# A change to a kernel

A Trainium2 kernel in raw Bass. Each change is traced through the code before it is run; then its result is given, and at the end why.

## The inputs

From the reference program:

~~~python
kernel_name = 'mk_seq_preln_d2_jaxref_r4_fa5cc8'
~~~

The reference program's inputs, by name, type and shape:

~~~text
L0_attn_hidden_states: float32 [16, 512, 256]
L0_attn_w_q: float32 [256, 256]
L0_attn_w_k: float32 [256, 256]
L0_attn_w_v: float32 [256, 256]
L0_attn_w_o: float32 [256, 256]
L0_ffn_fast_b: float32 [16, 16]
L0_ffn_w_fc: float32 [1024, 256]
L0_ffn_w_proj: float32 [256, 1024]
L0_ffn_u: float32 [1024, 16]
L0_ffn_v: float32 [16, 256]
L0_ffn_gate: float32 []
L1_attn_qkv_w: float32 [768, 256]
L1_attn_qkv_b: float32 [768]
L1_attn_out_w: float32 [256, 256]
L1_attn_out_b: float32 [256]
L1_ffn_W_in: float32 [2040, 256]
L1_ffn_b_in: float32 [2040]
L1_ffn_W_out: float32 [256, 2040]
~~~

## The kernel

This version passes the check below. Parts that the changes do not touch are left out, as marked.

~~~python
import concourse.bass as bass
from concourse import mybir
from contextlib import ExitStack
import numpy as np
F32 = mybir.dt.float32
F16 = mybir.dt.float16
ACT = mybir.ActivationFunctionType
ALU = mybir.AluOpType
AX = mybir.AxisListType
P = 128
B, S, D = 16, 512, 256
T = S // P
KD = D // P
H = 16
HD = D // H
HH = P // HD
G = 4
NG = H // G
# ... lines 19 to 21 left out
M0 = F0 // P
# ... lines 23 to 37 left out
PAIR = 2
PAIRS = B // PAIR
PHASES = 8
ATT = {0: 0, 1: 1, 4: 2, 5: 3}
NATT = len(ATT)
UNITS = PAIR * M0
# ... lines 44 to 46 left out
def build(nc, t, out):
    ctx = ExitStack()
    with ctx:
# ... lines 50 to 61 left out
        wpt = sb("wpt", [P, M0, D], F16)
# ... lines 63 to 81 left out
        oT = sb("oT", [P, NG + 1, S])
# ... lines 83 to 115 left out
        raw_fc = oT[:, 0:NG, :].rearrange("p a s -> p (a s)").rearrange("p (k n) -> p k n", k=KD)
        raw_pr = vn[:].rearrange("p a t h d -> p (a t h d)")[:, 0:M0 * D].rearrange("p (k n) -> p k n", k=M0)
# ... lines 118 to 147 left out
        qk_sb = sem("qk_sb")
# ... lines 149 to 161 left out
        oT_sb = sem("oT_sb")
        nat_ps = sem("nat_ps")
        rden_sb = sem("rden_sb")
        attn_sb = sem("attn_sb")
# ... lines 166 to 176 left out
        sq_lo = sem("sq_lo")
# ... lines 178 to 180 left out
        sel_ps = sem("sel_ps")
        masked_sb = sem("masked_sb")
        mhi_sb = sem("mhi_sb")
        mlo_sb = sem("mlo_sb")
        y_out = [sem(f"y_out{q}") for q in range(PAIR)]
        block = ctx.enter_context(nc.Block())
        loads = [
            (raw_fc, t["wfcT"].rearrange("(k p) n -> p k n", p=P)),
            (raw_pr, t["wprT"].rearrange("(k p) n -> p k n", p=P)),
            (fbs, t["fast_b"]), (uTs, t["uT"]), (vs, t["v"]), (gate[:], t["gate"]),
            (idf[:], t["idf"]), (idb[:], t["idb"].bitcast(F16)),
            *((raw_attn[:, i], w.rearrange("(k p) n -> p k n", p=P)) for i, w in enumerate(
                (t["wq0"], t["wk0"], t["wv0"], t["wo0"], t["wqkvT"][:, 0:D], t["wqkvT"][:, D:2 * D], t["wqkvT"][:, 2 * D:3 * D], t["wo1T"]))),
            (raw_in, t["winT"].rearrange("(k p) n -> p k n", p=P)),
            (raw_out[0:INNER, :, 0, :], t["woutT"].rearrange("(a n) e -> n a e", n=NODES)[0:INNER]),
            (raw_out[0:LEAVES, :, 1, :], t["woutT"].rearrange("(a n) e -> n a e", n=NODES)[INNER:NODES]),
            (bqk[:], t["bqk"]), (bv[:], t["bv"]),
            (bin_[:], t["bin"].rearrange("p (a n) -> p a n", n=2)),
            (anc[:], t["anc"].bitcast(F16)), (bo[:], t["bo"]), (thr[:], t["thr"]),
        ]
        ALL_IN = 16 * (len(loads) - PAIR)
        w_parts = [(raw_attn[:, 4 * l + i], w[l][:, HI], w[l][:, LO]) for l in range(2) for i, w in enumerate((wq, wk, wv, wo))]
        w_parts += [
            (raw_in, *(win[:, p].rearrange("p k a n -> p k (a n)") for p in (HI, LO))),
            (raw_out[0:INNER, :, 0, :], wout[0:INNER, HI, :, 0, :], wout[0:INNER, LO, :, 0, :]),
            (raw_out[0:LEAVES, :, 1, :], wout[0:LEAVES, HI, :, 1, :], wout[0:LEAVES, LO, :, 1, :]),
# ... lines 207 to 218 stand in the diff
        NFFN = len(FFN)
        def group_at(ph, g):
            return NG if ph % 2 and g == 0 else g
        def nat_h(ph):
            return h2 if ph == 1 else h[:]
        row_bank = bank[7].bitcast(F16)[0:ROWS]
        def sel_at(a, leaf):
            return bank[leaf if a < TREES - 4 else 6 + leaf]
        @block.sync
        def _(sp):
            for dst, src in loads[:-PAIR]:
                sp.dma_start(dst, src).then_inc(w_in, 16)
            for q in range(PAIR):
                sp.dma_start(*loads[len(loads) - PAIR + q]).then_inc(y_out[q], 16)
            def load(q, wrap):
                sp.dma_start(x[q][:], t["x"][bass.ds(wrap * PAIR + q, 1)].rearrange("o (t p) d -> p (o t) d", p=P)).then_inc(x_in[q], 16)
            load(0, 0)
            load(1, 0)
            sp.wait_ge(w_lo, len(w_parts))
            for half in range(2):
                sp.dma_start(kst[half * HALF + MROW:half * HALF + KROWS].rearrange("p q a s -> p (q a) s"),
                             t["krows"].bitcast(F16).rearrange("r (a s) -> r a s", a=H)).then_inc(krows_in, 16)
            def stack_up(n, ai, c):
                hf, (dst, slots) = c // 2, ((qst, QPART), (kst, KPART))[c % 2]
                for part in (HI, LO):
                    sp.wait_ge((qk_hi, qk_lo)[part], n * 4 + (c + 1))
# ... lines 245 to 249 left out
            def rows_up(n, ai, g):
                sp.wait_ge(mrow_sb, n * NG + (g + 1))
# ... lines 252 to 254 left out
            def send(b, q):
                sp.wait_ge(x_upd, (b * PHASES + 6 + q) * 2 + 2)
                sp.dma_start(out[bass.ds(b * PAIR + q, 1)].rearrange("o (t p) d -> p (o t) d", p=P),
                             xs[q].rearrange("p a (b d) -> p (a b) d", b=2)).then_inc(y_out[q], 16)
            def replace(b, q):
                sp.wait_ge(ln_h, b * (PHASES * T) + (7 + q) * T)
# ... lines 261 to 267 left out
            for b in range(PAIRS):
                more = b + 1 < PAIRS
                for ai in range(NATT):
                    n = b * NATT + ai
# ... lines 272 to 280 left out
                    else:
                        for g in range(1, NG):
# ... lines 283 to 287 left out
                sp.wait_ge(pv_step, b * (NATT * H) + NATT * H)
                replace(b, 0)
                replace(b, 1)
                n4 = (b + 1) * NATT
# ... lines 292 to 302 left out
            for q in range(PAIR):
                sp.wait_ge(x_in[q], 16 * PAIRS)
                sp.wait_ge(stack[q], (16 * 4 * SLOTS) * (PAIRS * NATT))
            sp.wait_ge(mstack[0], 64 * PAIRS * NATT)
        @block.gpsimd
        def _(pool):
# ... lines 309 to 312 left out
            def rstd_of(b, ph):
                pool.wait_ge(ln_mv, (b * PHASES + NORM[ph]) * 7 + 7)
                nc.gpsimd.tensor_tensor(rstd[:], vpe[:], mhalf[:], ALU.pow).then_inc(ln_rstd, 1)
            def qk_low(n, c):
                pool.wait_ge(qk_sb, n * 4 + (c + 1))
                nc.gpsimd.tensor_tensor(parts[:, LO, c, :], qk[:, c % 2, :], parts[:, HI, c, :], ALU.subtract).then_inc(qk_lo, 1)
            def split_maxima(n, l, g):
                u, k = g % 2, n * (4 * NG) + 4 * g
# ... lines 321 to 329 left out
            def add_bias(b, q):
                pool.wait_ge(ln_h, b * (PHASES * T) + (NORM[4 + q] + 1) * T)
                nc.gpsimd.tensor_tensor(x[q][:], x[q][:], bo[:].rearrange("p (o d) -> p o d", o=1).to_broadcast([P, T, D]),
                                        ALU.add).then_inc(xb_done, 1)
            def square(b, c):
                pool.wait_ge(relu_rd, b * UNITS + (c + 1))
                nc.gpsimd.tensor_tensor(r2[:, c % 4, :], rr[:, c % 4, :], rr[:, c % 4, :], ALU.mult).then_inc(sq, 1)
            def square_low(b, c):
                pool.wait_ge(sq_hi, b * UNITS + (c + 1))
                nc.gpsimd.tensor_tensor(rlo[:, c % M0, :], r2[:, c % 4, :], rhi[:, c % M0, :], ALU.subtract).then_inc(sq_lo, 1)
# ... lines 340 to 343 left out
            def attention_even(b, ph):
                n, l = b * NATT + ATT[ph], ph // 4
                if l:
                    rstd_of(b, 5)
                split_maxima(n, l, 1)
                qk_low(n + 1, 0)
                split_maxima(n, l, 2)
                qk_low(n + 1, 1)
                split_maxima(n, l, 3)
                if l:
                    add_bias(b, 0)
                qk_low(n + 1, 2)
                split_maxima(n + 1, l, 0)
                qk_low(n + 1, 3)
            def attention_odd(b, ph):
                n, l = b * NATT + ATT[ph], ph // 4
                split_maxima(n, l, 1)
                split_maxima(n, l, 2)
                split_maxima(n, l, 3)
                if l:
                    add_bias(b, 1)
                rstd_of(b, ph + 1)
            def leaf_low(b, a):
                for leaf, rows in ((0, INNER), (1, LEAVES)):
                    pool.wait_ge(mhi_sb, b * (2 * TREES) + (2 * a + leaf + 1))
                    nc.gpsimd.tensor_tensor(mlo[0:rows, a % 2, leaf, :], masked[0:rows, a % 2, leaf, :],
                                            mhi[0:rows, a % 2, leaf, :], ALU.subtract).then_inc(mlo_sb, 1)
            rstd_of(0, 0)
            for c in range(4):
                qk_low(0, c)
            split_maxima(0, 0, 0)
            rstd_of(0, 1)
            for b in range(PAIRS):
                more = b + 1 < PAIRS
                attention_even(b, 0)
# ... lines 379 to 399 stand in the diff
                attention_odd(b, 5)
                n4 = (b + 1) * NATT
                for a in range(TREES):
                    if a == 5:
                        rstd_of(b, 7)
                    if more and a == 6:
                        rstd_of(b + 1, 0)
                    if more and a == 9:
                        qk_low(n4, 0)
                        qk_low(n4, 1)
                    if more and a == 10:
                        rstd_of(b + 1, 1)
                    if more and a == 11:
                        qk_low(n4, 2)
                        qk_low(n4, 3)
                    leaf_low(b, a)
                    if more and a == 14:
                        split_maxima(n4, 0, 0)
        @block.scalar
        def _(act):
            act.wait_ge(w_in, ALL_IN)
            nc.scalar.activation(wabs, raw_fc.rearrange("p k n -> p (k n)"), ACT.Abs).then_inc(abs_done, 1)
            act.wait_ge(mean_ps, 2)
            nc.scalar.activation(wabs, raw_pr.rearrange("p k n -> p (k n)"), ACT.Abs).then_inc(abs_done, 1)
            act.wait_ge(g1_ps, 2)
# ... lines 425 to 429 left out
            def hT_high(b, ph, k):
                act.wait_ge(hT_ps, (b * PHASES + NORM[ph]) * KD + (k + 1))
                nc.scalar.activation(hT[ph % 2][:, HI, k, :], bank[T_BANK[ph][k]], ACT.Copy).then_inc(hT_hi, 1)
            def qk_read(n, ph, c):
                l = ph // 4
                act.wait_ge(qk_ps, n * 4 + (c + 1))
                scale = (1.0 if c % 2 else QSCALE) / WS
                bias = bqk[:, c:c + 1] if l else 0.0
                src = bank[Q_BANK[ph][c]]
                nc.scalar.activation(parts[:, HI, c, :], src, ACT.Identity, scale=scale, bias=bias).then_inc(qk_hi, 1)
                if c >= 2:
                    act.wait_ge(qk_lo, n * 4 + (c - 1))
                nc.scalar.activation(qk[:, c % 2, :], src, ACT.Identity, scale=scale, bias=bias).then_inc(qk_sb, 1)
# ... lines 443 to 446 left out
            def row_read(n, g):
                act.wait_ge(mrow_ps, n * NG + (g + 1))
# ... lines 449 to 451 left out
            def out_read(n, ph, g):
                act.wait_ge(pv_step, n * H + (g + 1) * T)
                nc.scalar.activation(oT[:, group_at(ph, g), :], bank[6], ACT.Copy).then_inc(oT_sb, 1)
# ... lines 455 to 457 left out
            def exps(b, ph, s, hf):
                n, g = b * NATT + ATT[ph], s // G
# ... lines 460 to 465 left out
            def attention_even(b, ph):
                n, nxt = b * NATT + ATT[ph], ph + 1
                for s in range(H):
# ... lines 469 to 474 left out
                    if s == 0 and nxt == 1:
                        hT_high(b, nxt, 0)
                        hT_high(b, nxt, 1)
                    if s in (2, 3) and nxt == 1:
                        qk_read(n + 1, nxt, s - 2)
                    if s in (1, 2) and nxt == 5:
                        hT_high(b, nxt, s - 1)
                    if s in (3, 4) and nxt == 5:
                        qk_read(n + 1, nxt, s - 3)
                    if s in (7, 8) and nxt < 4:
                        values(n + 1, nxt, s - 7)
                    if s in (11, 12):
                        qk_read(n + 1, nxt, s - 9)
            def attention_odd(b, ph):
                n, nxt = b * NATT + ATT[ph], ph + 1
                for s in range(H):
                    exps(b, ph, s, 0)
                    if s == 3:
                        out_read(n - 1, ph - 1, NG - 1)
# ... lines 494 to 500 left out
                    if s == 14:
                        hT_high(b, nxt, 0)
                        hT_high(b, nxt, 1)
            def relu(b, c):
                act.wait_ge(fc_ps, b * UNITS + (c + 1))
                if c >= 4:
                    act.wait_ge(sq, b * UNITS + (c - 3))
                nc.scalar.activation(rr[:, c % 4, :], bank[2 + c % 2], ACT.Relu, scale=1.0 / WS).then_inc(relu_rd, 1)
            def square_high(b, c):
                act.wait_ge(sq, b * UNITS + (c + 1))
                nc.scalar.activation(rhi[:, c % M0, :], r2[:, c % 4, :], ACT.Copy).then_inc(sq_hi, 1)
            hT_high(0, 0, 0)
            hT_high(0, 0, 1)
            qk_read(0, 0, 0)
            qk_read(0, 0, 1)
            values(0, 0, 0)
            values(0, 0, 1)
            qk_read(0, 0, 2)
            qk_read(0, 0, 3)
            row_read(0, 0)
            for b in range(PAIRS):
                more = b + 1 < PAIRS
                attention_even(b, 0)
                attention_odd(b, 1)
                n1 = b * NATT + 1
                relu(b, 0)
                relu(b, 1)
                square_high(b, 0)
# ... lines 529 to 556 stand in the diff
                n3, n4 = b * NATT + 3, (b + 1) * NATT
                for a in range(TREES):
                    for leaf, rows in ((1, LEAVES), (0, INNER)):
                        if leaf:
                            act.wait_ge(lg_ps, b * (2 * TREES) + (2 * a + 2))
                            if a >= 2:
                                act.wait_ge(masked_sb, b * (2 * TREES) + 2 * (a - 1))
                        else:
                            act.wait_ge(dec_sb, b * TREES + (a + 1))
                        nc.scalar.activation(actv[0:rows, a % 2, leaf, :], bank[2 + leaf][0:rows], ACT.Silu, scale=1.0 / WS,
                                             bias=bin_[0:rows, a % PAR, leaf:leaf + 1]).then_inc(lg_act, 1)
                    if a == 1:
                        out_read(n3, 5, NG - 1)
                    if a == 3:
                        attn_high(n3, 5, 0)
                        attn_high(n3, 5, 1)
                    if a == 6:
                        hT_high(b, 7, 0)
                        hT_high(b, 7, 1)
                    if more and a == 8:
                        hT_high(b + 1, 0, 0)
                        hT_high(b + 1, 0, 1)
                    if more and a == 9:
                        qk_read(n4, 0, 0)
                        qk_read(n4, 0, 1)
                    if more and a == 10:
                        values(n4, 0, 0)
                        values(n4, 0, 1)
                    if more and a == 11:
                        qk_read(n4, 0, 2)
                        qk_read(n4, 0, 3)
# ... lines 588 to 593 left out
        def _(dve):
# ... lines 595 to 624 left out
            nc.vector.tensor_tensor(v3(tgt, M0, D), raw_pr, bc(hlf, M0, D), ALU.is_gt).then_inc(tern, 1)
            nc.vector.tensor_tensor(v3(tlt, M0, D), raw_pr, bc(nhl, M0, D), ALU.is_lt).then_inc(tern, 1)
            dve.wait_ge(tern, 15)
            nc.vector.tensor_tensor(wpt[:], v3(tgt, M0, D), v3(tlt, M0, D), ALU.subtract).then_inc(tern, 1)
# ... lines 629 to 645 left out
            def moments(b, ph):
                m = b * PHASES + NORM[ph]
                even, odd = stats[:, :, 0:3], stats[:, :, 3:6]
                dve.wait_ge(ln_stats, m * T + T)
                nc.vector.tensor_tensor(mean[:], even[:, :, 1], odd[:, :, 1], ALU.add).then_inc(ln_mv, 1)
                nc.vector.tensor_tensor(dif[:], even[:, :, 1], odd[:, :, 1], ALU.subtract).then_inc(ln_mv, 1)
                nc.vector.tensor_tensor(vpe[:], even[:, :, 2], odd[:, :, 2], ALU.add).then_inc(ln_mv, 1)
                dve.wait_ge(ln_mv, m * 7 + 3)
                nc.vector.tensor_scalar(mean[:], mean[:], 0.5, None, ALU.mult).then_inc(ln_mv, 1)
                nc.vector.tensor_tensor(dif[:], dif[:], dif[:], ALU.mult).then_inc(ln_mv, 1)
                nc.vector.tensor_scalar(vpe[:], vpe[:], 1.0 / D, EPS, ALU.mult, ALU.add).then_inc(ln_mv, 1)
                dve.wait_ge(ln_mv, m * 7 + 6)
                nc.vector.scalar_tensor_tensor(vpe[:], dif[:], 0.25, vpe[:], ALU.mult, ALU.add).then_inc(ln_mv, 1)
            def normalise(b, ph):
                dve.wait_ge(ln_rstd, b * PHASES + (NORM[ph] + 1))
                for tt in range(T):
                    nc.vector.tensor_scalar(h[:, tt, :], x[ph % 2][:, tt, :], mean[:, tt:tt + 1], rstd[:, tt:tt + 1],
                                            ALU.subtract, ALU.mult).then_inc(ln_h, 1)
            def hT_low(b, ph, k):
                dve.wait_ge(hT_hi, (b * PHASES + NORM[ph]) * KD + (k + 1))
                nc.vector.tensor_tensor(hT[ph % 2][:, LO, k, :], bank[T_BANK[ph][k]], hT[ph % 2][:, HI, k, :], ALU.subtract).then_inc(hT_lo, 1)
# ... lines 667 to 682 left out
            def natural(n, ph, tt):
                nat = bank[N_BANK[ph][tt]].rearrange("p (a c) -> p a c", c=2 * HD)
                dve.wait_ge(nat_ps, n * T + (tt + 1))
                nc.vector.reciprocal(rden[:, tt, :], nat[:, :, HD]).then_inc(rden_sb, 1)
                dve.wait_ge(rden_sb, n * T + (tt + 1))
                nc.vector.tensor_tensor(nat_h(ph)[:, tt, :].rearrange("p (a d) -> p a d", d=HD), nat[:, :, 0:HD],
                                        rden[:, tt, :].rearrange("p (a o) -> p a o", o=1).to_broadcast([P, H, HD]),
                                        ALU.mult).then_inc(attn_sb, 1)
# ... lines 691 to 693 left out
            def attn_residual(b, ph, half):
                q = ph % 2
                dve.wait_ge(proj_ps, (b * NATT + ATT[ph]) * 2 + (half + 1))
                if ph // 4 == 1:
                    dve.wait_ge(xb_done, b * PAIR + (q + 1))
                nc.vector.scalar_tensor_tensor(halves(q)[:, half, :], bank[P_BANK[ph][half]], 1.0 / WS, halves(q)[:, half, :],
                                               ALU.mult, ALU.add).then_inc(x_upd, 1)
            def stats_after(b, ph, half):
                q = ph % 2
                dve.wait_ge(x_upd, (b * PHASES + DONE[ph]) * 2 + (half + 1))
                stats_of(q, 2 * half)
                stats_of(q, 2 * half + 1)
            def ffn_scale(b, q):
                for half in range(2):
                    dve.wait_ge(acc_ps, (b * NFFN + q) * 2 + (half + 1))
                    nc.vector.tensor_tensor(scaled[:, half, :], bank[4 + half], sclb[:].rearrange("p a d -> p (a d)"), ALU.mult).then_inc(scl_mul, 1)
# ... lines 710 to 715 left out
            def square_low(b, c):
                dve.wait_ge(sq_hi, b * UNITS + (c + 1))
                nc.vector.tensor_tensor(rlo[:, c % M0, :], r2[:, c % 4, :], rhi[:, c % M0, :], ALU.subtract).then_inc(sq_lo, 1)
            def attention_even(b, ph):
                n, l, nxt = b * NATT + ATT[ph], ph // 4, ph + 1
                for s in range(H):
                    ahead = (n, l, s + LEAD) if s + LEAD < H else (n + 1, l, s + LEAD - H)
                    maxima(*ahead, (0, 1))
                    if s == 0 and l:
                        stats_after(b, 3, 0)
                        stats_after(b, 3, 1)
                    if s == 1 and l:
                        normalise(b, 5)
                    if s == 1 and not l:
                        hT_low(b, nxt, 0)
                    if s in (2, 3) and l:
                        hT_low(b, nxt, s - 2)
# ... lines 733 to 735 left out
                    if s == 1 and not l:
                        hT_low(b, nxt, 1)
                    if s == 0 and l:
                        moments(b, 5)
            def attention_odd(b, ph):
                n, l, nxt = b * NATT + ATT[ph], ph // 4, ph + 1
                for s in range(H):
                    if s + LEAD < H:
                        maxima(n, l, s + LEAD, (0, 1))
                    if s in (4, 5):
                        natural(n - 1, ph - 1, s - 4)
                    if s in (7, 8):
                        natural(n - 1, ph - 1, s - 5)
                    if s in (9, 10):
                        attn_low(n - 1, ph - 1, s - 9)
                    if s in (11, 12):
                        attn_residual(b, ph - 1, s - 11)
                        stats_after(b, ph - 1, s - 11)
                    if s == 12:
                        moments(b, nxt)
                        normalise(b, nxt)
                    if s == 15:
                        hT_low(b, nxt, 0)
                        hT_low(b, nxt, 1)
                    if s + LEAD < H:
                        maxima(n, l, s + LEAD, (2, 3))
            arrived(0, 0)
            moments(0, 0)
            normalise(0, 0)
            hT_low(0, 0, 0)
            hT_low(0, 0, 1)
            for e in range(LEAD):
                maxima(0, 0, e, range(T))
            arrived(0, 1)
            moments(0, 1)
            normalise(0, 1)
            for b in range(PAIRS):
                more = b + 1 < PAIRS
                attention_even(b, 0)
                attention_odd(b, 1)
# ... lines 776 to 805 stand in the diff
                for i, (e, tt) in enumerate(lead):
                    if i == len(lead) - 1:
                        ffn_scale(b, 1)
                    maxima(n2, 1, e, (tt, tt + 1))
                attention_even(b, 4)
                attention_odd(b, 5)
                n3, n4 = b * NATT + 3, (b + 1) * NATT
                def lead_tiles(i):
                    e, tt = lead[i]
                    maxima(n4, 0, e, (tt, tt + 1))
                for a in range(TREES):
                    dve.wait_ge(lg_ps, b * (2 * TREES) + (2 * a + 1))
                    if a >= 2:
                        dve.wait_ge(sel_ps, b * (2 * TREES) + 2 * (a - 1))
                    nc.vector.tensor_scalar(dec[0:INNER, a % 2, :], bank[2][0:INNER], binw[0:INNER, a % PAR, 0:1], 0.0,
                                            ALU.add, ALU.is_gt).then_inc(dec_sb, 1)
                    if a == 2:
                        for tt in range(T):
                            natural(n3, 5, tt)
                    if a == 3:
                        attn_low(n3, 5, 0)
                        attn_low(n3, 5, 1)
                    if a == 4:
                        attn_residual(b, 5, 0)
                        stats_after(b, 5, 0)
                        attn_residual(b, 5, 1)
                        stats_after(b, 5, 1)
                    if a == 5:
                        moments(b, 7)
                        normalise(b, 7)
                    if a == 6:
                        hT_low(b, 7, 0)
                        hT_low(b, 7, 1)
                    if more and a == 6:
                        arrived(b + 1, 0)
                        moments(b + 1, 0)
                    if more and a == 7:
                        normalise(b + 1, 0)
                    if more and a == 8:
                        hT_low(b + 1, 0, 0)
                        hT_low(b + 1, 0, 1)
                    if a == 9:
                        tree_residual(b, 0)
                    if more and a == 10:
                        arrived(b + 1, 1)
                        moments(b + 1, 1)
                    if more and a == 12:
                        lead_tiles(0)
                    if more and a > 12:
                        lead_tiles(2 + 3 * (a - 13))
                        lead_tiles(3 + 3 * (a - 13))
# ... lines 857 to 864 left out
                    if more and a == 10:
                        normalise(b + 1, 1)
                    if more and a >= 12:
                        lead_tiles(1 + 3 * (a - 12))
                if more:
                    lead_tiles(11)
                tree_residual(b, 1)
                if more:
                    lead_tiles(12)
                    lead_tiles(13)
        @block.tensor
        def _(pe):
# ... lines 877 to 885 left out
            for k in range(M0):
                i = mm(bank[2][:, 0:D], onesp, wabs[:, k * D:(k + 1) * D], start=k == 0, stop=k == M0 - 1)
# ... lines 888 to 911 left out
            def transposed(b, ph, k):
                m = b * PHASES + NORM[ph]
                pe.wait_ge(ln_h, m * T + T)
                for tt in range(T):
                    i = nc.tensor.transpose(bank[T_BANK[ph][k]][:, tt * P:(tt + 1) * P], h[:, tt, k * P:(k + 1) * P], idf[:])
                i.then_inc(hT_ps, 1)
            def hT_read(b, ph, k):
                pe.wait_ge(hT_hi, (b * PHASES + NORM[ph]) * KD + (k + 1))
                pe.wait_ge(hT_lo, (b * PHASES + NORM[ph]) * KD + (k + 1))
# ... lines 921 to 945 left out
            def maxima_rows(n, g):
                pe.wait_ge(msplit, n * (4 * NG) + 4 * (g + 1))
                for tt in range(T):
                    i = nc.tensor.transpose(row_bank[:, tt * P:(tt + 1) * P], npart[:, g % 2, tt, :], idb[:])
                i.then_inc(mrow_ps, 1)
# ... lines 951 to 955 left out
            def weighted(n, ai, g, kt, halves=(0, 1)):
                if 0 in halves:
                    if kt == 0 and not (ai == 0 and g == 0):
                        pe.wait_ge(oT_sb, n * NG + g)
# ... lines 960 to 968 left out
            def natural(n, ph, tt):
                for g in range(NG):
                    i = nc.tensor.transpose(bank[N_BANK[ph][tt]][:, g * P:(g + 1) * P], oT[:, group_at(ph, g), tt * P:(tt + 1) * P], idf[:])
                i.then_inc(nat_ps, 1)
# ... lines 973 to 993 left out
            def attention_even(b, ph):
                ai, nxt = ATT[ph], ph + 1
                n = b * NATT + ai
                for s in range(H):
# ... lines 998 to 1003 left out
                    if s == G and nxt == 1:
                        pe.wait_ge(qk_sb, (n + 1) * 4 + 1)
# ... lines 1006 to 1013 left out
                    if s == 1 and nxt == 1:
                        hT_read(b, nxt, 0)
                        maxima_rows(n, 1)
                    if s == 2 and nxt == 1:
                        hT_read(b, nxt, 1)
                        qk_unit(n + 1, nxt, 0)
                    if s == 3 and nxt == 1:
                        pe.wait_ge(mrow_sb, n * NG + 2)
                        qk_unit(n + 1, nxt, 1)
                    if s == 1 and nxt == 5:
                        maxima_rows(n, 1)
                        transposed(b, nxt, 0)
                    if s == 2 and nxt == 5:
                        pe.wait_ge(mrow_sb, n * NG + 2)
                        transposed(b, nxt, 1)
                    if s == 3 and nxt == 5:
                        hT_read(b, nxt, 0)
                        hT_read(b, nxt, 1)
                        qk_unit(n + 1, nxt, 0)
                    if s == 4 and nxt == 5:
                        pe.wait_ge(qk_sb, (n + 1) * 4 + 1)
                        qk_unit(n + 1, nxt, 1)
                    if s == 5:
                        pe.wait_ge(qk_sb, (n + 1) * 4 + 2)
                        maxima_rows(n, 2)
                    if s == 6:
                        pe.wait_ge(mrow_sb, n * NG + 3)
# ... lines 1041 to 1046 left out
                    if s == 9:
                        pe.wait_ge(v_sb, (n + 1) * 2 + 2)
                        maxima_rows(n, 3)
                    if s == 10:
                        pe.wait_ge(mrow_sb, n * NG + 4)
# ... lines 1052 to 1054 left out
                    if s == 12:
                        pe.wait_ge(qk_sb, (n + 1) * 4 + 3)
                        qk_unit(n + 1, nxt, 3)
                    if s == 13:
                        pe.wait_ge(qk_sb, (n + 1) * 4 + 4)
                        maxima_rows(n + 1, 0)
            def attention_odd(b, ph):
                ai, nxt = ATT[ph], ph + 1
                n = b * NATT + ai
                for s in range(H):
# ... lines 1065 to 1070 left out
                    values_of = (n - 1, ai - 1, NG - 1, s) if s < G else (n, ai, s // G - 1, s % G)
# ... lines 1072 to 1075 left out
                    if s == 1:
                        maxima_rows(n, 1)
                    if s == 3:
                        pe.wait_ge(mrow_sb, n * NG + 2)
                        pe.wait_ge(oT_sb, n * NG)
                        natural(n - 1, ph - 1, 0)
                    if s == 4:
                        pe.wait_ge(attn_sb, (n - 1) * T + 1)
                        natural(n - 1, ph - 1, 1)
                    if s == 5:
                        pe.wait_ge(attn_sb, (n - 1) * T + 2)
                        maxima_rows(n, 2)
                    if s == 6:
                        pe.wait_ge(mrow_sb, n * NG + 3)
                        natural(n - 1, ph - 1, 2)
                    if s == 7:
                        pe.wait_ge(attn_sb, (n - 1) * T + 3)
                        natural(n - 1, ph - 1, 3)
                    if s == 8:
                        pe.wait_ge(attn_sb, (n - 1) * T + T)
                        attn_T(n - 1, ph - 1, 0)
                    if s == 9:
# ... lines 1098 to 1100 left out
                        maxima_rows(n, 3)
# ... lines 1102 to 1107 left out
                    if s == 14:
                        pe.wait_ge(mrow_sb, n * NG + NG)
                        transposed(b, nxt, 0)
                        transposed(b, nxt, 1)
            def hidden(b, c):
                if c not in (0, 1):
                    pe.wait_ge(relu_rd, b * UNITS + (c - 1))
                arrive = None
                if c % M0 == 0:
                    def arrive(k):
                        hT_read(b, 2 + c // M0, k)
                by_weight(bank[2 + c % 2], wfc, c % M0 * P, P, hT[c // M0], arrive).then_inc(fc_ps, 1)
            def project(b, c):
                k = c % M0
                pe.wait_ge(sq_lo, b * UNITS + (c + 1))
                for tt in range(T):
                    for part in (rhi, rlo):
                        i = mm(bank[4 + tt // 2][:, tt % 2 * D:(tt % 2 + 1) * D], part[:, k, tt * P:(tt + 1) * P], wpt[:, k, :],
                               start=k == 0 and tt % 2 == 0 and part is rhi, stop=k == M0 - 1 and part is rlo, skip_group_check=True)
                    if k == M0 - 1 and tt % 2:
                        i.then_inc(acc_ps, 1)
            def logits(b, a):
                if a >= 1:
                    pe.wait_ge(lg_act, b * (2 * TREES) + 2 * a)
                for leaf, rows in ((0, INNER), (1, LEAVES)):
                    arrive = None
                    if a % PAR == 0 and leaf == 0:
                        def arrive(k):
                            hT_read(b, 6 + a // PAR, k)
# ... lines 1137 to 1157 left out
            hT_read(0, 0, 0)
            hT_read(0, 0, 1)
            qk_unit(0, 0, 0)
            qk_unit(0, 0, 1)
            pe.wait_ge(qk_sb, 1)
            v_unit(0, 0, 0)
            pe.wait_ge(qk_sb, 2)
            v_unit(0, 0, 1)
            pe.wait_ge(v_sb, 1)
            qk_unit(0, 0, 2)
            pe.wait_ge(v_sb, 2)
            qk_unit(0, 0, 3)
            pe.wait_ge(stack[0], 16 * 4 * SLOTS)
            for e in range(LEAD):
                for tt in range(T):
                    maxima(0, 0, e, tt, False)
                if e == 4:
                    pe.wait_ge(qk_sb, 4)
                    maxima_rows(0, 0)
            for b in range(PAIRS):
                more = b + 1 < PAIRS
                attention_even(b, 0)
                attention_odd(b, 1)
                n1, n2 = b * NATT + 1, b * NATT + 2
                weighted(n1, 1, NG - 1, 0)
                hidden(b, 0)
                weighted(n1, 1, NG - 1, 1)
                hidden(b, 1)
                weighted(n1, 1, NG - 1, 2)
                hidden(b, 2)
# ... lines 1188 to 1254 stand in the diff
                weighted(n3, 3, NG - 1, 0)
                for a in range(TREES):
                    logits(b, a)
                    if a == 0:
                        weighted(n3, 3, NG - 1, 1)
                    if a == 1:
                        weighted(n3, 3, NG - 1, 2)
                        weighted(n3, 3, NG - 1, 3)
                    if a == 2:
                        pe.wait_ge(oT_sb, n3 * NG + NG)
                        natural(n3, 5, 0)
                        natural(n3, 5, 1)
                    if a == 3:
                        pe.wait_ge(attn_sb, n3 * T + T)
                        attn_T(n3, 5, 0)
                        attn_T(n3, 5, 1)
                    if a == 4:
                        pe.wait_ge(aT_hi, n3 * KD + KD)
                        pe.wait_ge(aT_lo, n3 * KD + KD)
                        projected(n3, 5, 0)
                    if a == 6:
                        transposed(b, 7, 0)
                        transposed(b, 7, 1)
                    if more and a == 8:
                        transposed(b + 1, 0, 0)
                        transposed(b + 1, 0, 1)
                    if more and a == 9:
                        hT_read(b + 1, 0, 0)
                        hT_read(b + 1, 0, 1)
                        qk_unit(n4, 0, 0)
                    if more and a == 10:
                        pe.wait_ge(qk_sb, n4 * 4 + 1)
# ... lines 1287 to 1290 left out
                    if more and a >= 13:
                        lead_tiles(n4, 0, 2 + 3 * (a - 13))
                    if a == PAR + 2:
                        pe.wait_ge(x_upd, (b * PHASES + 6) * 2 + 2)
                    if a >= 2:
                        tree_sum(b, a - 2)
                    if a == 2:
                        pe.wait_ge(attn_sb, n3 * T + 1)
                        natural(n3, 5, 2)
                        pe.wait_ge(attn_sb, n3 * T + 2)
                        natural(n3, 5, 3)
# ... lines 1302 to 1305 left out
                    if more and a == 10:
                        pe.wait_ge(qk_sb, n4 * 4 + 2)
# ... lines 1308 to 1311 left out
                    if more and a == 12:
                        pe.wait_ge(masked_sb, b * (2 * TREES) + 2 * a)
                        pe.wait_ge(qk_sb, n4 * 4 + 4)
                    if more and a >= 12:
                        lead_tiles(n4, 0, 0 if a == 12 else 3 + 3 * (a - 13))
                    select(b, a)
                    if more and a >= 12:
                        lead_tiles(n4, 0, 1 + 3 * (a - 12))
                tree_sum(b, TREES - 2)
                if more:
                    lead_tiles(n4, 0, 11)
                pe.wait_ge(masked_sb, b * (2 * TREES) + 2 * TREES)
                if more:
                    maxima_rows(n4, 0)
                tree_sum(b, TREES - 1)
                if more:
                    lead_tiles(n4, 0, 12)
                    lead_tiles(n4, 0, 13)
                pe.wait_ge(x_upd, (b + 1) * (2 * PHASES))
# ... lines 1331 to 1387 left out
~~~

## The check

Each version is built for the chip and then run in the instruction-level simulator with its race detector on. The run must end, and the outputs must be finite and agree with the reference within bounds. A version can fail by a data race, a semaphore race, a deadlock, NaN or inf, wrong values, a read of memory that it has not written, or a refusal by the build. The simulator fills memory that was never written with NaN and refuses most reads of bytes that still belong to an earlier tile.

## Change 1, to the kernel above

~~~diff
--- before.py
+++ after.py
@@ -207,12 +207,11 @@
             (raw_fc, wfc[:, HI], wfc[:, LO]),
         ]
         TERN = 18
-        NORM = {0: 0, 1: 1, 2: 2, 4: 3, 3: 4, 5: 5, 6: 6, 7: 7}
-        DONE = {0: 0, 2: 1, 1: 2, 3: 3, 4: 4, 5: 5, 6: 6, 7: 7}
+        NORM = DONE = {ph: ph for ph in range(PHASES)}
         T_BANK = {0: (7, 6), 1: (7, 6), 2: (1, 7), 3: (6, 7), 4: (0, 1), 5: (6, 7), 6: (1, 7), 7: (7, 6)}
         Q_BANK = {0: (6, 7, 6, 7), 1: (6, 7, 7, 7), 4: (0, 1, 6, 7), 5: (7, 7, 7, 7)}
         V_BANK = {0: (6, 7), 1: (7, 7), 4: (0, 1), 5: (7, 7)}
-        N_BANK = {0: (7, 7, 7, 7), 1: (7, 0, 1, 7), 4: (7, 7, 7, 7), 5: (7, 6, 7, 6)}
+        N_BANK = {0: (7, 7, 7, 7), 1: (7, 0, 1, 6), 4: (7, 7, 7, 7), 5: (7, 6, 7, 6)}
         A_BANK = {0: (7, 0), 1: (0, 1), 4: (7, 0), 5: (7, 6)}
         P_BANK = {0: (1, 0), 1: (7, 6), 4: (1, 0), 5: (7, 6)}
         FFN = {2: 0, 3: 1, 6: 2, 7: 3}
@@ -379,21 +378,27 @@
                 attention_odd(b, 1)
                 for c in range(M0):
                     square(b, c)
+                rstd_of(b, 3)
                 ffn_residual(b, 0)
+                n2 = b * NATT + 2
+                square(b, 8)
                 rstd_of(b, 4)
-                rstd_of(b, 3)
-                n2 = b * NATT + 2
-                for c in range(4):
-                    qk_low(n2, c)
-                square(b, 8)
                 square(b, 9)
-                square_low(b, 8)
-                for c in range(10, 15):
+                square(b, 10)
+                square(b, 11)
+                qk_low(n2, 0)
+                qk_low(n2, 1)
+                pool.wait_ge(sq_lo, b * UNITS + 11)
+                square_low(b, 11)
+                square(b, 12)
+                qk_low(n2, 2)
+                qk_low(n2, 3)
+                square_low(b, 12)
+                for c in (13, 14):
                     square(b, c)
-                    square_low(b, c - 1)
+                    square_low(b, c)
                 split_maxima(n2, 1, 0)
                 square(b, 15)
-                square_low(b, 14)
                 square_low(b, 15)
                 ffn_residual(b, 1)
                 attention_even(b, 4)
@@ -529,28 +534,38 @@
                 relu(b, 2)
                 square_high(b, 1)
                 out_read(n1, 1, NG - 1)
-                for c in range(3, M0):
-                    relu(b, c)
-                    square_high(b, c - 1)
-                square_high(b, M0 - 1)
+                relu(b, 3)
+                square_high(b, 2)
+                relu(b, 4)
+                square_high(b, 3)
+                square_high(b, 4)
                 attn_high(n1, 1, 0)
                 attn_high(n1, 1, 1)
+                for c in range(5, M0):
+                    relu(b, c)
+                    square_high(b, c)
                 n2 = b * NATT + 2
-                hT_high(b, 4, 0)
-                hT_high(b, 4, 1)
-                qk_read(n2, 4, 0)
-                qk_read(n2, 4, 1)
                 hT_high(b, 3, 0)
                 hT_high(b, 3, 1)
-                qk_read(n2, 4, 2)
-                qk_read(n2, 4, 3)
                 relu(b, 8)
                 relu(b, 9)
                 square_high(b, 8)
-                for c in range(10, UNITS):
+                relu(b, 10)
+                square_high(b, 9)
+                square_high(b, 10)
+                hT_high(b, 4, 0)
+                hT_high(b, 4, 1)
+                relu(b, 11)
+                qk_read(n2, 4, 0)
+                qk_read(n2, 4, 1)
+                square_high(b, 11)
+                relu(b, 12)
+                qk_read(n2, 4, 2)
+                qk_read(n2, 4, 3)
+                square_high(b, 12)
+                for c in (13, 14, 15):
                     relu(b, c)
-                    square_high(b, c - 1)
-                square_high(b, 15)
+                    square_high(b, c)
                 row_read(n2, 0)
                 attention_even(b, 4)
                 attention_odd(b, 5)
@@ -776,30 +791,35 @@
                 n1 = b * NATT + 1
                 square_low(b, 0)
                 square_low(b, 1)
-                for tt in range(3):
+                for tt in range(T):
                     natural(n1, 1, tt)
                 square_low(b, 2)
-                natural(n1, 1, 3)
-                for c in range(3, M0):
-                    square_low(b, c)
-                ffn_scale(b, 0)
+                square_low(b, 3)
                 attn_low(n1, 1, 0)
                 attn_low(n1, 1, 1)
+                square_low(b, 4)
+                square_low(b, 5)
+                attn_residual(b, 1, 0)
+                attn_residual(b, 1, 1)
+                stats_after(b, 1, 0)
+                stats_after(b, 1, 1)
+                square_low(b, 6)
+                moments(b, 3)
+                square_low(b, 7)
+                normalise(b, 3)
+                ffn_scale(b, 0)
+                hT_low(b, 3, 0)
+                hT_low(b, 3, 1)
                 stats_after(b, 2, 0)
                 stats_after(b, 2, 1)
                 moments(b, 4)
-                attn_residual(b, 1, 0)
-                attn_residual(b, 1, 1)
+                square_low(b, 8)
                 normalise(b, 4)
-                stats_after(b, 1, 0)
-                stats_after(b, 1, 1)
+                square_low(b, 9)
                 hT_low(b, 4, 0)
                 hT_low(b, 4, 1)
-                moments(b, 3)
-                normalise(b, 3)
+                square_low(b, 10)
                 n2 = b * NATT + 2
-                hT_low(b, 3, 0)
-                hT_low(b, 3, 1)
                 values(n2, 4, 0)
                 values(n2, 4, 1)
                 lead = [(e, tt) for e in range(LEAD) for tt in (0, 2)]
@@ -1188,67 +1208,79 @@
                 weighted(n1, 1, NG - 1, 3)
                 project(b, 0)
                 hidden(b, 3)
+                pe.wait_ge(oT_sb, n1 * NG + NG)
+                for tt in range(T):
+                    natural(n1, 1, tt)
                 project(b, 1)
-                pe.wait_ge(oT_sb, n1 * NG + NG)
-                natural(n1, 1, 0)
-                natural(n1, 1, 1)
-                natural(n1, 1, 2)
                 hidden(b, 4)
                 project(b, 2)
-                pe.wait_ge(attn_sb, n1 * T + 1)
-                natural(n1, 1, 3)
-                for c in range(5, M0):
-                    hidden(b, c)
-                    project(b, c - 2)
-                project(b, 6)
-                project(b, 7)
                 pe.wait_ge(attn_sb, n1 * T + T)
                 attn_T(n1, 1, 0)
                 attn_T(n1, 1, 1)
+                hidden(b, 5)
+                project(b, 3)
                 pe.wait_ge(aT_hi, n1 * KD + KD)
                 pe.wait_ge(aT_lo, n1 * KD + KD)
                 projected(n1, 1, 0)
                 projected(n1, 1, 1)
+                hidden(b, 6)
+                project(b, 4)
+                hidden(b, 7)
+                project(b, 5)
+                project(b, 6)
+                project(b, 7)
+                transposed(b, 3, 0)
+                transposed(b, 3, 1)
+                hidden(b, 8)
+                hidden(b, 9)
+                hidden(b, 10)
+                project(b, 8)
                 transposed(b, 4, 0)
                 transposed(b, 4, 1)
+                hidden(b, 11)
+                project(b, 9)
                 hT_read(b, 4, 0)
                 hT_read(b, 4, 1)
                 qk_unit(n2, 4, 0)
                 qk_unit(n2, 4, 1)
-                transposed(b, 3, 0)
-                transposed(b, 3, 1)
+                project(b, 10)
+                hidden(b, 12)
                 pe.wait_ge(qk_sb, n2 * 4 + 1)
                 v_unit(n2, 4, 0)
                 pe.wait_ge(qk_sb, n2 * 4 + 2)
                 v_unit(n2, 4, 1)
-                hT_read(b, 3, 0)
                 qk_unit(n2, 4, 2)
-                hT_read(b, 3, 1)
                 qk_unit(n2, 4, 3)
-                hidden(b, 8)
-                hidden(b, 9)
-                hidden(b, 10)
                 lead = [(e, tt) for e in range(LEAD) for tt in (0, 2)]
                 def lead_tiles(n, ai, i):
                     e, tt = lead[i]
                     maxima(n, ai, e, tt)
                     maxima(n, ai, e, tt + 1)
+                project(b, 11)
                 pe.wait_ge(v_sb, n2 * 2 + 2)
                 lead_tiles(n2, 2, 0)
+                hidden(b, 13)
                 lead_tiles(n2, 2, 1)
-                project(b, 8)
-                for c in range(11, UNITS):
-                    lead_tiles(n2, 2, 2 * (c - 11) + 2)
-                    hidden(b, c)
-                    lead_tiles(n2, 2, 2 * (c - 11) + 3)
-                    project(b, c - 2)
-                    if c == UNITS - 1:
-                        pe.wait_ge(qk_sb, n2 * 4 + 4)
-                        maxima_rows(n2, 0)
+                project(b, 12)
+                lead_tiles(n2, 2, 2)
+                lead_tiles(n2, 2, 3)
+                hidden(b, 14)
+                lead_tiles(n2, 2, 4)
+                lead_tiles(n2, 2, 5)
+                project(b, 13)
+                lead_tiles(n2, 2, 6)
+                lead_tiles(n2, 2, 7)
+                hidden(b, 15)
+                lead_tiles(n2, 2, 8)
+                lead_tiles(n2, 2, 9)
+                project(b, 14)
+                lead_tiles(n2, 2, 10)
+                pe.wait_ge(qk_sb, n2 * 4 + 4)
+                maxima_rows(n2, 0)
+                lead_tiles(n2, 2, 11)
                 lead_tiles(n2, 2, 12)
-                project(b, 14)
+                project(b, 15)
                 lead_tiles(n2, 2, 13)
-                project(b, 15)
                 attention_even(b, 4)
                 attention_odd(b, 5)
                 n3, n4 = b * NATT + 3, (b + 1) * NATT
~~~

### Trace

1. Hunks in order.
- Tables: `NORM` and `DONE` become the identity (only 1, 2, 3, 4 move); `N_BANK[1][3]` goes from 7 to 6.
- Pool: `rstd_of(b, 3)` comes before 4; squares 8 to 15 are reordered; Pool keeps `square_low` 11 to 15 behind a new wait on `sq_lo`.
- ACT: `attn_high`, `hT_high(3)`, `hT_high(4)` and the `qk_read`s are interleaved with `relu` and `square_high`.
- DVE: takes `square_low` 0 to 10; the phase 1 residual and norm 3 come before norm 4.
- PE: same units reordered; `hT_read(b, 3, k)` remains only inside `hidden(b, 8)`; one `attn_sb` wait before the fourth `natural` is gone.

UNITS is 16 because `sq_lo` serves c = 0..15, so M0 = 8.

2. Do the norm counters match the new order? At b = 0, norms 0, 1, 2 leave `ln_stats` at 12, `ln_mv` at 21, `ln_h` at 12. DVE then runs `stats_after(b, 1, ·)`, giving `ln_stats` 16, and `moments(b, 3)` waits 3*4+4 = 16. Pool's `rstd_of(b, 3)` waits 28, `normalise(b, 3)` waits `ln_rstd` 4, and `transposed(b, 3)` waits `ln_h` 16. Norm 4 uses 20, 35, 5 and 20. Pool issues 3 then 4, DVE likewise, and so do PE and ACT for `hT_ps` (8, then 10). `add_bias(b, 0)` waits for `NORM[4]`, now 20, which is still after `normalise(b, 4)`. These agree.

3. Does `x_upd` count the right writer? Phase 0 leaves 2. `attn_residual(b, 1, ·)` gives 3 and 4, and `stats_after(b, 1, ·)` waits (0+1)*2+1 = 3 and 4. Pool's `ffn_residual(b, 0)` could race those increments if it ran early. Its product comes from `ffn_scale(b, 0)`, which DVE issues after both stats calls; the body of `ffn_residual` is left out, but its data needs `scl_mul`. Then 5 and 6 belong to phase 2, matching `DONE[2]` = 2. Ordered.

4. `sq_lo` has two incrementing engines. DVE supplies 1..11; `pool.wait_ge(sq_lo, b * UNITS + 11)` precedes Pool's first, so 12..16 are Pool's alone. For b+1, DVE's first needs `sq_hi`, which needs Pool's `square(b+1, 0)`, queued after `square_low(b, 15)`. No wait can be met by two different sets of increments.

5. Is an r2 slot overwritten early? `square(c)` writes slot c%4, read by `square_low(c-4)`. It waits `relu_rd`, thus `hidden(c)`. PE order is p1 h4, p2 h5, p3 h6, p4 h7, p7 h8 h9 h10 p8 h11 p9 p10 h12 p11 h13 p12 h14 p13 h15. Each h(c) follows p(c-4) or later, and p waits `sq_lo`. For c = 4: p1 means lows 0, 1 done. For c = 12: p10 covers 8. For c = 15: p13 covers 11. On ACT, `square_high(c-4)` precedes `relu(c)` everywhere (c = 9: high 5; c = 11: high 7). `rr` is held by `act.wait_ge(sq, ...)`. rhi and rlo slot 0 is reused at c = 8, behind `hidden(b, 8)`, which follows `project(b, 7)`; matmuls complete in program order.

6. Banks 4 and 5: `project(b, 8)` restarts them with `start`. Has `ffn_scale(b, 0)` finished reading? It waits `sq_lo` 9, incremented by DVE's `square_low(b, 8)`, which DVE issues after `ffn_scale(b, 0)` on a strict FIFO. Covered.

7. Bank 6 for `natural(n1, 1, 3)`: the previous content is the weighted sum read by `out_read`. `pe.wait_ge(oT_sb, n1 * NG + NG)` stands before the four transposes. Banks 7, 0, 1 last had DVE readers in phase 1 work; `project(b, 0)` waited for `square_low(b, 0)`, behind all of them. The four banks differ, so the dropped `attn_sb` +1 wait guards nothing. `attn_T` into 0, 1 waits `attn_sb` T+T; `projected` into 7, 6 follows that wait too.

8. Later banks. `transposed(b, 3)` into 6, 7 waits `ln_h` 16, after both residual reads. `transposed(b, 4)` into 0, 1 follows the `aT_hi` and `aT_lo` waits. `qk_unit(n2, 4, 0/1)` follows `hT_read(b, 4, ·)`. `v_unit` follows `qk_sb` +1, +2. `qk_unit` 2, 3 into 6, 7 need the phase 3 hT reads finished; the explicit waits were removed, yet `hidden(b, 8)` has c % M0 == 0 and performs `hT_read(b, 2 + 1, k)`, earlier on the queue. Row bank 7 follows `qk_sb` +4.

9. Buffers h and hT. `normalise(b, 4)` overwrites h after `hT_low(b, 3, 1)`, which transitively waits `hT_ps` of phase 3. `hT_high(b, 4)` writes hT[0], last read by `hidden(b, 7)`, before `transposed(b, 4)`. Hidden 8..15 read hT[1], untouched until phase 5. rstd and vpe: `moments(b, 4)` comes after `normalise(b, 3)`, which waited for Pool.

10. Deadlock, first part. relu0, 1, 2 and highs 0, 1 need h0..h2; `out_read` needs weighted 3. The naturals then run, DVE after low 1. p1, h4, p2 (high 2 needs relu3, h3). ACT's `attn_high` sits after relu4 and high 4; h4 is before `attn_T`. h5, p3 need low 3. `projected` needs `attn_low`, before low 4. h7 needs relu5. p6 needs low 6, behind the residuals, whose `projected` is issued. p7 needs low 7, behind only `moments(b, 3)`. Pool's squares 0..7 then reach `rstd_of(b, 3)`.

11. Second part. p8 needs low 8, behind `stats_after(b, 2)` and so Pool's `ffn_residual(b, 0)`, which precedes square 8; high 8 needs relu9, h9, issued. `rstd_of(b, 4)` needs `moments(b, 4)`, before low 8. `transposed(b, 4)` needs `normalise(b, 4)`, after low 8: fine. p9's high 9 needs relu10, h10. ACT's `hT_high(4)` needs no later unit. relu11 needs h11, issued before the qk units. p10 needs low 10, after `hT_low(4)`. relu12 needs h12, issued before `v_unit`. `qk_read` 2 needs `qk_lo` +1; Pool reaches it after square 11. p11 needs low 11, behind `qk_low` 0, 1 and count 11: met. `qk_low` 1 precedes low 11, so stacks for `lead_tiles` need only relu11.

12. Tail. h13, p12, h14, p13, h15, p14 each need from PE only already issued units, `qk_unit` 2 and 3 among them. `split_maxima(n2, 1, 0)` needs heads 0..3, tiles 0..7; PE has issued 0..10 before `maxima_rows`. `ffn_scale(b, 1)` stands before DVE's tile 13, and `project(b, 15)` is issued before PE's tile 13. The cycle does not close.

13. SBUF aliases of h2 and rhi are in left-out declarations, so their new overlap with the FFN cannot be checked here. New operands are the same instructions; Pool touches no PSUM.

14. Forecast: no ordering gap appears. The riskiest new access is `project(b, 8)` restarting banks 4 and 5, closed by DVE's order of `ffn_scale(b, 0)` before `square_low(b, 8)` and the wait `sq_lo` 9. The remaining doubt is an unseen alias. The version is expected to pass.

Verdict before the run: it passes the check (chance of passing: 87 in 100).

### Result

The version passed the check.

## Why change 1 passed

A near version failed with a semaphore race:

~~~text
SemaphoreRace: Pool (I-1728) increments semaphore 158:sq_lo from 11 to 12 and is not ordered after PE (I-18753)'s wait for it >= 11, which can be met by DVE (I-9775) (incremented it to 11) and also by this update: on hardware the wait may pass after either.
~~~

From that version to this one:

~~~diff
--- before.py
+++ after.py
@@ -389,4 +389,5 @@
                 qk_low(n2, 0)
                 qk_low(n2, 1)
+                pool.wait_ge(sq_lo, b * UNITS + 11)
                 square_low(b, 11)
                 square(b, 12)
~~~

`sq_lo` changes owner mid-pair. DVE's last is `square_low(b, 10)` (count 11) and Pool's first is `square_low(b, 11)` (count 12). PE's `project(b, 10)` waits for 11.

Pool's low 11 itself waits only for `sq_hi` 12. That needs `hidden(b, 11)` and, by ACT's queue, the reads of `qk_unit(n2, 4, 0)` and `qk_unit(n2, 4, 1)`. PE issues all of these before `project(b, 10)`, so they order Pool after neither PE's wait nor DVE's low 10. An early Pool increment could supply the eleventh count while `rlo` slot 2 lacks DVE's result.

The near version lacks `pool.wait_ge(sq_lo, b * UNITS + 11)`. Its message names that situation: Pool going from 11 to 12, PE's wait for >= 11, DVE's increment to 11. The added line lets Pool increment only once DVE's eleven counts exist. The rule followed here, that an increment which a wait does not count is ordered after that wait or after the increments it counted, is read off the message and this version's pass.

In the earlier kernel the handover was at low 8. There `hidden(b, 8)` stood behind `project(b, 7)`, whose wait for 8 had already passed, so no extra line was needed.

The trace in hindsight. The forecast was right, and step 4 decided it: DVE gives 1 to 11, the Pool wait holds back 12 to 16. It did not name PE's wait for 11, which the message supplies.

Step 10 is false in "h5, p3 need low 3": `hidden(b, 5)` waits for `relu_rd` 4, and only `project(b, 3)` waits for `sq_lo` 4. The absence of a cycle is unaffected.

Step 3's `ffn_residual`, step 7's last readers of bank 0 and step 12's needs of `split_maxima` rest on left-out lines, and step 13 admits unseen aliases. The pass settles these for the simulator only; a chip run is not run.

To carry over. When a reordering moves the point where one semaphore's increments pass from one engine to another, check that the new engine's first increment is ordered, for each wait that does not count it, either after the increments which that wait counted, as the added line does, or after the wait itself, as in the earlier kernel.
